# A change to a kernel

A Trainium2 kernel in raw Bass. Each change is traced through the code before it is run; then its result is given, and at the end why.

## The inputs

From the reference program:

~~~python
kernel_name = 'mk_seq_postln_d2_jaxref_r4_633cd6'
~~~

The reference program's inputs, by name, type and shape:

~~~text
L0_attn_x: float32 [4, 1024, 256]
L0_attn_A: float32 [16]
L0_attn_W_b: float32 [16, 256]
L0_attn_b_b: float32 [16]
L0_attn_W_c: float32 [256, 16]
L0_attn_b_c: float32 [256]
L0_attn_D: float32 [256]
L0_attn_W_t: float32 [1, 256]
L0_attn_b_t: float32 [1]
L0_attn_W_o: float32 [256, 256]
L0_attn_b_o: float32 [256]
L0_ffn_Wg: float32 [256, 8]
L0_ffn_W1: float32 [8, 256, 512]
L0_ffn_b1: float32 [8, 512]
L0_ffn_W2: float32 [8, 512, 256]
L0_ffn_b2: float32 [8, 256]
L1_attn_ln_w: float32 [256]
L1_attn_ln_b: float32 [256]
L1_attn_W_qkv: float32 [256, 768]
L1_attn_b_qkv: float32 [768]
L1_attn_W_proj: float32 [256, 256]
L1_attn_b_proj: float32 [256]
L1_ffn_w_gate: float32 [704, 256]
L1_ffn_w_up: float32 [704, 256]
L1_ffn_w_down: float32 [256, 704]
~~~

## The kernel

This version passes the check below. Parts that the changes do not touch are left out, as marked.

~~~python
from contextlib import ExitStack
import numpy as np
import concourse.bass as bass
from concourse import mybir
F32 = mybir.dt.float32
F32R = mybir.dt.float32r
U32 = mybir.dt.uint32
ALU = mybir.AluOpType
ACT = mybir.ActivationFunctionType
AX = mybir.AxisListType
P = 128
B, S, D = 4, 1024, 256
# ... lines 13 to 31 left out
I = 704
# ... lines 33 to 54 left out
    def inc(self, ins, times=1, by=1):
        ins.then_inc(self.sem, by)
        self.seen += times * by
    def wait(self, eng, b, n, ahead=0):
        eng.wait_ge(self.sem, b * self.per + (ahead * self.per + n))
# ... lines 60 to 62 left out
    def inc(self, ins, by=1):
        ins.then_inc(self.sem, by)
        self.seen += by
    def wait(self, eng, n):
        eng.wait_ge(self.sem, n)
def transformer(nc, xT, state_cols, WtT, WbT, Wc4, WoT, Dv, bo, sel, Wg, W1, b1, W2, b2, rev,
                lnw_d, lnb_d, Wqkv, bqkv_d, Wproj, bproj, w_gate, w_up, w_down, ident_d, out):
    ctx = ExitStack()
    with ctx:
# ... lines 72 to 197 left out
        XQ = Pf[0]
        OB = XQ.rearrange("p (t d) -> p t d", t=TT)
        XW = Pf[1][:, TT * D // 2:]
# ... lines 201 to 203 left out
        XM = [XW[:, 2 * D:4 * D], OTf[:, 5 * I:5 * I + 2 * D]]
# ... lines 205 to 231 left out
        flows = dict(
# ... lines 233 to 238 left out
            xq=2, zq=2 + TT, am=2 + TT, xr=2, px=8, xm=2, xp=2, gup=TT, sg=TT, hh=TT, hq=TT, htp=TT, htv=TT, dp=TT, dr=TT,
            outd=16, ahead=0, chain=0,
        )
        F = {k: Flow(sem("f_" + k), v) for k, v in flows.items()}
# ... lines 243 to 403 left out
                    maxima_row(p - 1)
                for p in range(NB, NP):
                    maxima_row(2 * (p - NB) + NB - 1)
                    stack(p)
                    maxima_row(2 * (p - NB) + NB)
                for u in range(2 * (NP - NB) + NB - 1, NU):
                    maxima_row(u)
        @block.gpsimd
        def _(pool):
            pool.memset(ones[:, :], 1.0).then_inc(s_one, 1)
            pool.wait_ge(C["lw"].sem, 1)
            for b in range(2):
                for k in range(2):
                    for t in range(TT):
                        ins = pool.tensor_scalar(lowhot[b][:, k * TT + t, :], lane[:, :], low[:, b, k, t:t + 1],
                                                 token[:, b * TT + t:b * TT + t + 1], ALU.is_equal, ALU.mult)
            C["lh"].inc(ins)
            for q in range(2):
                C[f"mid{q}"].wait(pool, 16 * B // 2)
            pool.wait_ge(C["ix"].sem, 2)
            for k in range(TILES):
                if k >= 3:
                    pool.wait_ge(C["tp"].sem, k - 2)
                for a in range(SA):
                    C[("xa", "xb", "xc")[k % 3]].inc(pool.indirect_dma_start(
                        Xm[k % 3][:, a, :], None, x_mid[:, :], bass.IndirectOffsetOnAxis(idx[:, SA * k + a:SA * k + a + 1], 0)), by=16)
            def fetch(b):
                fetch_slots(b)
                fetch_rows(b)
            def fetch_rows(b):
                F["xin"].inc(pool.dma_start(
                    Xin, x_mid.rearrange("(n p) d -> p n d", p=P)[:, bass.ds(b * TT, TT), :]), by=16)
            def fetch_slots(b):
                F["cp"].inc(pool.tensor_copy(posb[:, :, :], posy[:, bass.ds(b, 1), :, :].rearrange("p o k t -> p (o k) t")))
                F["svc"].inc(pool.tensor_copy(svb[:, :, :], sv[:, bass.ds(b, 1), :, :].rearrange("p o k t -> p (o k) t")))
            def gather(n):
                t, k = n // 2, n % 2
                F[f"gat{t // 2}"].inc(pool.indirect_dma_start(
                    (Y1, Y2)[k][:, t, :], None, y_slot[:, :], bass.IndirectOffsetOnAxis(posb[:, k, t:t + 1], 0)), by=16)
            def residual(b, ahead):
                F["xw"].wait(pool, b, TT, ahead)
                F["xn"].inc(pool.tensor_copy(X[:, :, :], XN))
            def first_keys(b, ahead):
                F["qkv"].wait(pool, b, 4, ahead)
                for row, part in enumerate((Kh[DH:2 * DH, 0, :].bitcast(F32), Kh[DH:2 * DH, 0, :].bitcast(F32), Kl[0][DH:2 * DH, :].bitcast(F32))):
                    at = ROW + row * DH
                    F["kst"].inc(pool.dma_start(Ks[at:at + DH, 0, :].bitcast(F32), part), by=16)
            def value_ones(b, ahead):
                F["xn"].wait(pool, b, 1, ahead)
                F["vm"].inc(pool.memset(V[:, :, :, DH:32], 1.0))
            def sequence(b, more):
                def split_maxima(u):
                    F["neg"].wait(pool, b, u + 1)
                    if u:
                        F["slp"].wait(pool, b, turn_slot(u - 1) + 1)
                    F["nmh"].inc(pool.tensor_copy(NMs[:, :, 0, :], NM[:, u % 2, :, :]))
                    F["nmh"].wait(pool, b, u + 1)
                    F["nms"].inc(pool.tensor_tensor(NMs[:, :, 1, :], NM[:, u % 2, :, :], NMs[:, :, 0, :].bitcast(F32), ALU.subtract))
                for u in range(NU):
                    split_maxima(u)
                    if more and u == FETCH:
                        F["vv"].wait(pool, b, TT)
                        fetch(b + 1)
                        F["cp"].wait(pool, b, 1, 1)
                        F["kst"].wait(pool, b, KST)
                        for k in range(NB):
                            F[f"stk{k}"].wait(pool, b, STK - (0 if k else KST))
                    if more and FETCH <= u < FETCH + TT:
                        gather(u - FETCH)
                    if more and u == UPPER:
                        for k in range(NB):
                            F[f"stk{k}"].wait(pool, b, NP // NB * STK - (0 if k else KST))
                    if more and UPPER <= u < UPPER + TT // 2:
                        for n in range(2):
                            gather(TT + 2 * (u - UPPER) + n)
                w, nb = 2 * D, 2 * D // BLK
                blocks = lambda v: v.rearrange("p (k w) -> p k w", w=BLK)
                spread = lambda v, g: v[:, g * nb:(g + 1) * nb].unsqueeze(2).to_broadcast([P, nb, BLK])
                xq = [XQ[:, (2 + k) * w:(3 + k) * w] for k in range(2)]
                for k in range(2):
                    F["xr"].wait(pool, b, k + 1)
                    F["px"].inc(pool.tensor_tensor(blocks(xq[k]), X[:, 4 + 2 * k:6 + 2 * k, :].rearrange("p t (k w) -> p (t k) w", w=BLK),
                                                   spread(qin, 2 + k), ALU.mult))
                for k in range(2):
                    F["xm"].wait(pool, b, k + 1)
                    F["px"].inc(pool.tensor_scalar(XM[k], XM[k], 1.0, STEP, ALU.max, ALU.mult))
                    F["px"].wait(pool, b, 2 + 3 * k + 1)
                    F["px"].inc(pool.tensor_tensor(xq[k], xq[k], XM[k], ALU.add))
                    F["px"].wait(pool, b, 2 + 3 * k + 2)
                    F["px"].inc(pool.tensor_tensor(xq[k], xq[k], XM[k], ALU.subtract))
                    F["px"].wait(pool, b, 2 + 3 * k + 3)
                    F["xp"].inc(pool.tensor_tensor(blocks(xq[k]), blocks(xq[k]), spread(qsc, 2 + k), ALU.mult))
                if more:
                    F["dr"].wait(pool, b, TT)
                    residual(b, 1)
                    first_keys(b, 1)
                    F["stk0"].wait(pool, b, STK - KST, 1)
                F["xa"].wait(pool, b, TT - 2 + TT // 2)
                F["xd"].wait(pool, b, 2 + TT // 2)
                F["outd"].inc(pool.dma_start(out.rearrange("(n p) d -> p n d", p=P)[:, bass.ds(b * TT, TT), :], OB), by=16)
                F["outd"].wait(pool, b, 16)
                if more:
                    value_ones(b, 1)
            pool.wait_ge(C["py"].sem, 1)
            fetch_slots(0)
            F["cp"].wait(pool, 0, 1)
            pool.wait_ge(C["sta"].sem, 16 * ((TILES + 1) // 2))
            pool.wait_ge(C["stb"].sem, 16 * (TILES // 2))
            pool.wait_ge(s_room, 1)
            for n in range(2 * TT):
                gather(n)
                if n == 1:
                    fetch_rows(0)
            residual(0, 0)
            first_keys(0, 0)
            value_ones(0, 0)
            for b in range(B - 1):
                sequence(b, True)
            sequence(B - 1, False)
            pool.wait_ge(s_one, 1 + 16 * 2 * NB)
        @block.scalar
        def _(act):
            act.preload_act_table_set("natural_log_exp_and_others")
            act.wait_ge(s_const, N_CONST)
            act.wait_ge(C["gt"].sem, 1)
            C["gte"].inc(act.activation(XT[:, 0, 0:HALF], PS[:, 4, :], ACT.Copy))
            act.wait_ge(s_proT, 1)
            C["hm"].inc(act.activation(Hm, PS[:, 7, 0:D], ACT.Copy))
            act.wait_ge(s_proT, 2)
            act.wait_ge(s_pro, 2)
            act.activation(aa.rearrange('p (h n) -> p h n', h=NH), PS[:, 0:2, :], ACT.Exp, scale=-1.0, bias=cols[:, 6:7]).then_inc(s_proA, 1)
            act.activation(bu.rearrange('p (h n) -> p h n', h=NH), PS[:, 2:4, :], ACT.Identity, bias=cols[:, 2:3]).then_inc(s_proA, 1)
            act.wait_ge(C["ht"].sem, 1)
            C["hte"].inc(act.activation(XT[:, 1, 0:D], PS[:, 6, 0:D], ACT.Copy))
            act.wait_ge(C["gw"].sem, 1)
            C["gw"].inc(act.activation(Gm[:, :, D:DW], PS[:, 5, E:E + DC * E].rearrange("p (c e) -> p c e", c=DC), ACT.Copy))
            act.wait_ge(C["hw"].sem, 1)
            for b in range(B):
                ins = act.activation(Hz[32 * b:32 * b + 32, b, D:DW], PS[32 * b:32 * b + 32, 5, 4 * E:5 * E], ACT.Copy)
            C["hw"].inc(ins)
            act.wait_ge(s_scan, 1)
            act.activation(aa[:, :], aa[:, :], ACT.Exp, scale=cols[:, 0:1]).then_inc(s_proA, 1)
            def normalise(h):
                b, q = h // 2, h // 2 % 2
                act.wait_ge(C["ve"].sem, h + 1)
                C["rs"].inc(act.activation(lnv[:, 0, 0:4], ve[:, 0, 0:4], ACT.Ln))
                act.wait_ge(C["rs"].sem, 2 * h + 1)
                C["rs"].inc(act.activation(y0[:, 0, 0:4], lnv[:, 0, 0:4], ACT.Exp, scale=-0.5))
                act.wait_ge(C["nm"].sem, h + 1)
                if b >= 2 and h % 2 == 0:
                    C[f"mid{q}"].wait(act, 16 * (b // 2))
                for t in range(4):
                    C["xn"].inc(act.activation(Xa[q][:, 4 * (h % 2) + t, :], PS[:, 4 * (h % 2) + t, 0:D], ACT.Identity,
                                               scale=rsA[:, 4 * (h % 4) + t:4 * (h % 4) + t + 1],
                                               bias=nmA[:, 4 * (h % 4) + t:4 * (h % 4) + t + 1]))
            for h in range(2 * B):
                normalise(h)
                if h in (4, 7):
                    act.wait_ge(C["df"].sem, 1 + h // 7)
                    C["ee"].inc(act.activation(r1[:, 5, :], r1[:, 4, :], ACT.Exp))
            act.wait_ge(s_late, N_LATE)
            def x_turned(k):
                act.wait_ge(C["tp"].sem, k + 1)
                if k >= 2:
                    act.wait_ge(C["hp"].sem, HC * (k - 1))
                C["te"].inc(act.activation(XTh[k % 2], PS[:, 0, :].rearrange("p (c n) -> p c n", c=DC), ACT.Copy))
            def first_high(k):
                act.wait_ge(C["w1a" if k % 2 == 0 else "w1b"].sem, 16 * (k // 2 + 1))
                if k >= 2:
                    act.wait_ge(C["hp"].sem, HC * (k - 1))
                C["wh"].inc(act.activation(W1h[k % 2], W1t[k % 2], ACT.Copy))
            first_high(0)
            x_turned(0)
            first_high(1)
# ... lines 578 to 619 left out
            def sequence(b, more):
                def evac_o(p):
                    F["pv"].wait(act, b, 2 * KT * (p + 1))
                    F["ov"].inc(act.activation(OP[:, p, :], PS[:, 7, :], ACT.Copy))
                def late_root(i, rows):
                    g = slice(rows[0], rows[-1] + 1)
                    F["vel"].wait(act, b, i + 1)
                    F["rsl"].inc(act.activation(ll[:, g], vl[:, g], ACT.Ln))
                    F["rsl"].wait(act, b, 2 * i + 1)
                    F["rsl"].inc(act.activation(yl[:, g], ll[:, g], ACT.Exp, scale=-0.5))
                def late_rows(i, rows):
                    F["nml"].wait(act, b, i + 1)
                    for t in rows:
                        F["xa"].inc(act.activation((OB if i == 2 else X)[:, t, :], R2[:, t, :], ACT.Identity, scale=rl[:, t:t + 1], bias=nl[:, t:t + 1]))
                qk_evac(b, 0, range(4, 8))
                for t in range(TT):
                    F["vp"].wait(act, b, t + 1)
                    if t == TT // 2:
                        F["xn"].wait(act, b, 1)
                    F["vv"].inc(act.activation(V[:, t, :, 0:DH], PS[:, value_bank(t), 0:D].rearrange("p (h d) -> p h d", d=DH),
                                               ACT.Copy))
                def maxima_rows(u):
                    i = turn_slot(u)
                    F["slp"].wait(act, b, i + 1)
                    if u >= 2:
                        F[f"mrow{u % 2}"].wait(act, b, 16 * 2 * (u // 2))
                    F["mrc"].inc(act.activation(MR[:, u % 2, :], PS[0:2 * TT, slot_bank(i), 0:P], ACT.Copy))
                maxima_rows(0)
                for n in range(NU * KT):
                    F["bp"].wait(act, b, n + 1)
                    if n >= 4:
                        F["pv"].wait(act, b, n - 3)
                    F["ex"].inc(act.activation(weights_of(n), PS[:, 2 * (n % 2):2 * (n % 2) + 2, :], ACT.Exp, scale=0.25))
                    if n > 2 and n % (2 * KT) == 1:
                        evac_o(n // (2 * KT) - 1)
                    for u in range(1, NU):
                        if turn_step(u) == n:
                            maxima_rows(u)
                evac_o(NP - 1)
                if more:
                    ahead_root(b, 1)
                for n in range(TT):
                    F["mp"].wait(act, b, n + 1)
                    for c in range(DC):
                        ins = act.activation(MT[:, c, n * P:(n + 1) * P], PS[:, 4 + n % 2, c * P:(c + 1) * P],
                                             ACT.Identity, bias=bqkv[:, 2 * DC + c:2 * DC + c + 1])
                    F["mt"].inc(ins)
                    if n == TT - 2:
                        late_root(0, halves[0])
                late_rows(0, (2, 3))
                def x_evac(k):
                    F["trp"].wait(act, b, 4 + k + 1)
                    w = 2 - k
                    for t in range(2 * k, 2 * k + w):
                        ins = act.activation(XFh[:, :, t * P:(t + 1) * P],
                                             PS[:, 4 + k, t % 2 * D:(t % 2 + 1) * D].rearrange("p (c n) -> p c n", c=DC), ACT.Copy)
                    F["xt"].inc(ins)
                def magnitude(k, m, z):
                    F["zq"].wait(act, b, k + 1)
                    F["am"].inc(act.activation(m, z, ACT.Abs, scale=1.0 / FINE))
                def silu(t):
                    F["gup"].wait(act, b, t + 1)
                    if t:
                        F["hh"].wait(act, b, t)
                    F["sg"].inc(act.activation(SGb.rearrange("p (a n) -> p a n", a=2), PS[:, 0:2, 0:IH], ACT.Silu))
                def h_evac(t):
                    F["htp"].wait(act, b, t + 1)
                    if t + 3 < TT:
                        n = t + 3
                        F["xl"].inc(act.activation(XFh[:, :, n * P:(n + 1) * P],
                                                   PS[:, 5, D:2 * D].rearrange("p (c n) -> p c n", c=DC), ACT.Copy))
                    if t:
                        F["dp"].wait(act, b, t)
                    act.activation(HT[:, 0:4, :], PS[:, 4, :].rearrange("p (c n) -> p c n", c=4), ACT.Copy)
                    act.activation(HT[:, 4, :], PS[:, 5, 0:P], ACT.Copy)
                    F["htv"].inc(act.activation(HT[0:I - 5 * P, 5, :], PS[0:I - 5 * P, 5, P:2 * P], ACT.Copy))
                w = 2 * D
                magnitude(0, XQ[:, 0:w], XW[:, 0:w])
                x_evac(0)
                late_root(1, halves[1])
                act.preload_act_table_set("silu_and_others")
                late_rows(1, halves[1])
                magnitude(1, XQ[:, w:2 * w], XW[:, 0:w])
                silu(0)
                x_evac(1)
                for k in range(2):
                    F["px"].wait(act, b, k + 1)
                    F["xm"].inc(act.activation(XM[k], XQ[:, (2 + k) * w:(3 + k) * w], ACT.Abs))
                for t in range(TT - 1):
                    magnitude(2 + t, qm_h, qn_h)
                    if t:
                        h_evac(t - 1)
                    silu(t + 1)
                    if more and t in (3, 4):
                        next_rows(b, 1, halves[t - 3])
                    if more and t == 5:
                        next_residual(halves[0])
                h_evac(TT - 2)
                magnitude(1 + TT, qm_h, qn_h)
                if more:
                    turned(b, 1)
                    next_residual(halves[1])
                act.preload_act_table_set("natural_log_exp_and_others")
                if more:
                    F["xw"].wait(act, b, TT, 1)
                    qk_evac(b, 1, (0,))
                h_evac(TT - 1)
                if more:
                    qk_evac(b, 1, (1, 2))
                late_root(2, range(TT))
                if more:
                    qk_evac(b, 1, (3,))
                late_rows(2, halves[1])
            ahead_root(0, 0)
            next_rows(0, 0, range(TT))
            turned(0, 0)
            F["xw"].wait(act, 0, TT)
            qk_evac(0, 0, range(4))
            for b in range(B - 1):
                sequence(b, True)
            sequence(B - 1, False)
        @block.tensor
        def _(pe):
            pe.wait_ge(s_const, N_CONST)
            for b in range(B):
                for c in range(DC):
                    pe.matmul(PS[32 * b:32 * b + 32, 7, 0:D], wc_sb[:, c, :], wo_sb[:, c, :], start=(c == 0), stop=False)
                ins = pe.matmul(PS[32 * b:32 * b + 32, 7, 0:D], sel_sb[:, :], bo_sb[:, :], start=False, stop=True)
            ins.then_inc(s_proT, 1)
            pe.wait_ge(s_pro, 6)
            for c in range(DC):
                for o in range(DC):
                    ins = pe.transpose(PS[:, 4, (c * DC + o) * P:(c * DC + o + 1) * P], Gm[:, c, o * P:(o + 1) * P], ident[:, :])
            C["gt"].inc(ins)
            for c in range(DC):
                ins = pe.matmul(PS[:, 5, 0:E], ones_sq[:, :], wg_sb[:, c, :], start=(c == 0), stop=(c == DC - 1))
            C["wgs"].inc(ins)
            pe.wait_ge(s_wq, 16 * B)
            for m, w in enumerate((wt_sb, wb_sb)):
                for h in range(NH):
                    for c in range(DC):
                        for b in range(B):
                            ins = pe.matmul(PS[32 * b:32 * b + 32, 2 * m + h, :], w[:, c, :],
                                            xTb[b][:, c, h * HALF:(h + 1) * HALF], start=(c == 0), stop=(c == DC - 1),
                                            skip_group_check=True)
            ins.then_inc(s_proT, 1)
            pe.wait_ge(C["hm"].sem, 1)
            for o in range(DC):
                ins = pe.transpose(PS[:, 6, o * P:(o + 1) * P], Hm[:, o * P:(o + 1) * P], ident[:, :])
            C["ht"].inc(ins)
            pe.wait_ge(C["gte"].sem, 1)
            pe.wait_ge(C["wgc"].sem, 1)
            for c in range(DC):
                for o in range(DC):
                    ins = pe.matmul(PS[:, 5, (c + 1) * E:(c + 2) * E], GT[:, c, o, :], wgc[:, o, :], start=(o == 0), stop=(o == DC - 1))
            C["gw"].inc(ins)
            pe.wait_ge(C["hte"].sem, 1)
            pe.wait_ge(C["gw"].sem, 2)
            for o in range(DC):
                ins = pe.matmul(PS[:, 5, 4 * E:5 * E], HmT[:, o, :], wgc[:, o, :], start=(o == 0), stop=(o == DC - 1))
            C["hw"].inc(ins)
            pe.wait_ge(C["hw"].sem, 2)
            pe.wait_ge(s_scan, 2)
            def state_out(h):
                b = h // 2
                if h >= 2:
                    pe.wait_ge(C["lc"].sem, h - 1)
                for q in range(4):
                    if h >= 2:
                        pe.wait_ge(C["xn"].sem, 4 * (h - 2) + q + 1)
                    t = 4 * (h % 2) + q
                    o = PS[:, t, 0:DW]
                    for c in range(DC):
                        pe.matmul(o, xTb[b][:, c, t * P:(t + 1) * P], Gm[:, c, :], start=(c == 0), stop=False)
                    C["l0"].inc(pe.matmul(o, hh_sb[:, t * P:(t + 1) * P], Hz[:, b, :], start=False, stop=True))
            def identities(n, bank):
# ... lines 796 to 895 left out
            def sequence(b, more):
# ... lines 897 to 1034 left out
                XQv = XQ.rearrange("p (t d) -> p t d", t=TT)
# ... lines 1036 to 1104 left out
        def _(dve):
# ... lines 1106 to 1252 left out
            dve.sem_inc(C["py"].sem, 1)
# ... lines 1254 to 1391 left out
            def sequence(b, more):
# ... lines 1393 to 1435 left out
                    negated_maxima(u)
                F["xn"].wait(dve, b, 1)
                for t in range(TT):
                    ins = dve.scalar_tensor_tensor(X[:, t, :], X[:, t, :], 2.0, bproj_sb[:, :], ALU.mult, ALU.add)
                F["x2"].inc(ins)
                if more:
                    for g in range(TT // 2):
                        combine(b, 1, step, (2 * g, 2 * g + 1))
                    ahead_variance(step)
                def proj_add(n):
                    F["pr"].wait(dve, b, n + 1)
                    if n == 0:
                        F["x2"].wait(dve, b, 1)
                    F["rr"].inc(dve.tensor_tensor(R2[:, n, :], PS[:, 6 + n % 2, 0:D], X[:, n, :], ALU.add))
                def ffn_add(t):
                    F["dp"].wait(dve, b, t + 1)
                    F["dr"].inc(dve.tensor_tensor(R2[:, t, :], PS[:, 6 + t % 2, 0:D], X[:, t, :], ALU.add))
                for n in range(TT):
                    i, qh = n // 2, n % 2
                    F["op"].wait(dve, b, i + 1)
                    heads = PS[:, 2 * (i % 2):2 * (i % 2) + 2, :].rearrange("p k (h q c) -> p (k h) q c", q=2, c=32)
                    if n:
                        F["on"].wait(dve, b, n)
                    link(dve.reciprocal(rc[:, qh, :], heads[:, :, qh, DH]))
                    if n >= 2:
                        F["mp"].wait(dve, b, n - 1)
                    F["on"].inc(dve.tensor_tensor(ON[n % 2].rearrange("p (h d) -> p h d", d=DH), heads[:, :, qh, 0:DH],
                                                  rc[:, qh, :].unsqueeze(2).to_broadcast([P, HEADS, DH]), ALU.mult))
                    if n >= 2:
                        proj_add(n - 2)
                    if n == 6:
                        late_variance(0, late_statistics("rr", n - 3), halves[0])
                    elif n >= 3:
                        late_statistics("rr", n - 3)
                late_scale(0, halves[0])
                late_own(X, (0, 1))
                Xf = X[:, :, :].rearrange("p t d -> p (t d)")
                w = 2 * D
                nb = w // BLK
                x_of = lambda g: Xf[:, g * w:(g + 1) * w]
                b_of = lambda g: slice(g * nb, (g + 1) * nb)
                def quant_x(g, meanwhile):
                    if g:
                        F["xa"].wait(dve, b, 2 * g)
                        F["xq"].wait(dve, b, g)
                    else:
                        F["xd"].wait(dve, b, 2)
                    block_scales(x_of(g), P, w, b_of(g), link)
                    F["xq"].inc(round_blocks(b, g, x_of(g), w, b_of(g), XQ[:, g * w:(g + 1) * w], XW[:, 0:w], XQ[:, g * w:(g + 1) * w],
                                             link, meanwhile))
                def maxima_x(g):
                    F["xa"].wait(dve, b, 2 * g)
                    link(dve.tensor_reduce(qmx[:, b_of(g)], x_of(g).rearrange("p (k w) -> p k w", w=BLK), AX.X, ALU.max,
                                           apply_absolute_value=True))
                def scales_x(g):
                    link(dve.tensor_scalar(qsc[:, b_of(g)], qmx[:, b_of(g)], 1.0 / 6.0, 1e-12, ALU.mult, ALU.max))
                    link(dve.tensor_scalar(qmx[:, b_of(g)], qsc[:, b_of(g)], 1.0 + 2.0 ** -22, None, ALU.mult))
                    F["xr"].inc(dve.reciprocal(qin[:, b_of(g)], qmx[:, b_of(g)]))
                def x_low(t):
                    if t < 2:
                        F["xt"].wait(dve, b, 4 + 1)
                        at = slice(0, 2 * P)
                        src = PS[:, 4, :].rearrange("p (t c n) -> p c t n", t=2, c=DC)
                        split = lambda v: v[:, :, at].rearrange("p c (t n) -> p c t n", t=2)
                    else:
                        if t == 2:
                            F["xt"].wait(dve, b, 4 + 2)
                        else:
                            F["htv"].wait(dve, b, t - 2)
                        at = slice(t * P, (t + 1) * P)
                        src = PS[:, 5, (t > 2) * D:(t > 2) * D + D].rearrange("p (c n) -> p c n", c=DC)
                        split = lambda v: v[:, :, at]
                    F["xlo"].inc(dve.tensor_tensor(split(XFl), src, split(XFh).bitcast(F32), ALU.subtract))
                def sixth():
                    proj_add(TT - 2)
                    late_statistics("rr", TT - 3)
                F["mp"].wait(dve, b, TT - 1)
                quant_x(0, sixth)
                proj_add(TT - 1)
                late_statistics("rr", TT - 2)
# ... lines 1516 to 1525 stand in the diff
                                                  SGb.rearrange("p (a n) -> p a n", a=2), ALU.mult))
                    F["hh"].wait(dve, b, t + 1)
# ... lines 1528 to 1533 stand in the diff
                            late_statistics("dr", t - 3)
                    def room():
                        if t + 2 < TT:
                            x_low(t + 2)
                        if t:
                            F["htp"].wait(dve, b, t)
                    F["hq"].inc(round_blocks(b, 2 + t, Hb, I, h_b, HQ, qn_h, qm_h, link, meanwhile, room))
                    if more and t == 2:
                        ahead_norm(b, 1, step)
                ffn_add(TT - 2)
                late_statistics("dr", TT - 3)
                late_statistics("dr", TT - 2)
                if more:
                    F["htp"].wait(dve, b, TT)
                    qk_low(b, 1, (0, 1))
                ffn_add(TT - 1)
                late_variance(2, late_statistics("dr", TT - 1), range(TT))
                if more:
                    qk_low(b, 1, (2,))
                F["xa"].wait(dve, b, TT - 2)
                late_scale(2, range(TT))
                if more:
                    qk_low(b, 1, (3,))
                late_own(OB, halves[0])
                assert links[0] == CHAIN, links
                assert not more or steps[0] == AHEAD, steps
            first = [0]
            step = linked(0, "ahead", first)
            for g in range(TT // 2):
                combine(0, 0, step, (2 * g, 2 * g + 1))
            ahead_variance(step)
            ahead_norm(0, 0, step)
            F["nm"].wait(dve, 0, 1)
            for t in range(TT):
                F["xw"].inc(dve.tensor_scalar(XN[:, t, :], R[:, t, :], rstd[:, 0, t:t + 1], nmr[:, 0, t:t + 1], ALU.mult, ALU.add))
            qk_low(0, 0, range(4))
            for b in range(B - 1):
                sequence(b, True)
            sequence(B - 1, False)
        assert all(f.seen in (f.per, 2 * f.per, B * f.per) for f in F.values())
def kernel(L0_attn_x, L0_attn_A, L0_attn_W_b, L0_attn_b_b, L0_attn_W_c, L0_attn_b_c, L0_attn_D, L0_attn_W_t,
           L0_attn_b_t, L0_attn_W_o, L0_attn_b_o, L0_ffn_Wg, L0_ffn_W1, L0_ffn_b1, L0_ffn_W2, L0_ffn_b2,
           L1_attn_ln_w, L1_attn_ln_b, L1_attn_W_qkv, L1_attn_b_qkv, L1_attn_W_proj, L1_attn_b_proj,
           L1_ffn_w_gate, L1_ffn_w_up, L1_ffn_w_down):
    import concourse.bacc as bacc
    from concourse.bass_utils import run_bass_kernel_spmd
    f = lambda a: np.asarray(a)
    chunks = lambda a: f(a).reshape(-1, P).T
    zeros = lambda *s: np.zeros(s, np.float32)
    pad = lambda a: np.tile(np.concatenate([np.broadcast_to(f(a), (N,)), zeros(N)]), B)
    first = np.tile(np.concatenate([zeros(N), np.ones(N, np.float32)]), B)
    arrays = dict(
        xT=f(L0_attn_x).reshape(B * S, D).T,
        state_cols=np.stack([pad(L0_attn_A), pad(L0_attn_b_t), pad(L0_attn_b_b), first], 1),
        WtT=np.repeat(f(L0_attn_W_t).T, 32, 1),
        WbT=np.concatenate([f(L0_attn_W_b).T, zeros(D, N)], 1),
        Wc4=np.concatenate([f(L0_attn_W_c), f(L0_attn_b_c)[:, None], zeros(D, N - 1)], 1),
        WoT=f(L0_attn_W_o).T,
        Dv=chunks(L0_attn_D),
        bo=f(L0_attn_b_o)[None],
        sel=np.eye(32, dtype=np.float32)[N:N + 1],
        Wg=f(L0_ffn_Wg),
        W1=f(L0_ffn_W1),
        b1=chunks(L0_ffn_b1),
        W2=f(L0_ffn_W2),
        b2=f(L0_ffn_b2),
        rev=np.tile(np.arange(E, 0, -1, dtype=np.float32), (P, TT)),
        lnw_d=chunks(L1_attn_ln_w),
        lnb_d=chunks(L1_attn_ln_b),
        Wqkv=f(L1_attn_W_qkv),
        bqkv_d=chunks(L1_attn_b_qkv),
        Wproj=f(L1_attn_W_proj),
        bproj=f(L1_attn_b_proj)[None],
        w_gate=f(L1_ffn_w_gate),
        w_up=f(L1_ffn_w_up),
        w_down=f(L1_ffn_w_down),
        ident_d=np.eye(P, dtype=np.float32),
    )
    arrays = {k: np.ascontiguousarray(v) for k, v in arrays.items()}
    nc = bacc.Bacc("TRN2", target_bir_lowering=False, num_devices=1)
# ... lines 1614 to 1618 left out
~~~

## The check

Each version is built for the chip and then run in the instruction-level simulator with its race detector on. The run must end, and the outputs must be finite and agree with the reference within bounds. A version can fail by a data race, a semaphore race, a deadlock, NaN or inf, wrong values, a read of memory that it has not written, or a refusal by the build. The simulator fills memory that was never written with NaN and refuses most reads of bytes that still belong to an earlier tile.

## Change 1, to the kernel above

~~~diff
--- before.py
+++ after.py
@@ -1516,10 +1516,7 @@
                 late_variance(1, late_statistics("rr", TT - 1), halves[1])
                 x_low(0)
                 late_scale(1, halves[1])
-                quant_x(1, lambda: maxima_x(2))
-                scales_x(2)
-                maxima_x(3)
-                scales_x(3)
+                quant_x(1, lambda: None)
                 for t in range(TT):
                     F["sg"].wait(dve, b, t + 1)
                     F["hh"].inc(dve.tensor_tensor(Hb.rearrange("p (a n) -> p a n", a=2), PS[:, 2:4, 0:IH],
@@ -1528,6 +1525,9 @@
                     h_b = slice(0, I // BLK)
                     block_scales(Hb, P, I, h_b, link)
                     def meanwhile():
+                        if t < 2:
+                            maxima_x(2 + t)
+                            scales_x(2 + t)
                         if t >= 2:
                             ffn_add(t - 2)
                         if t >= 3:
~~~

### Trace

1. The diff, in order.
 - Hunk 1: in the vector `sequence`, `quant_x(1, lambda: maxima_x(2))`, `scales_x(2)`, `maxima_x(3)`, `scales_x(3)` become `quant_x(1, lambda: None)`. It touches `qmx`, `qsc`, `qin`, waits on `xa`, and both increments of `xr`.
 - Hunk 2: in `meanwhile()` of the FFN loop, `maxima_x(2 + t)` and `scales_x(2 + t)` are added for t = 0 and 1. `xr` 1 is now raised inside iteration t = 0 and `xr` 2 inside iteration t = 1.

2. Do the counts still match? `scales_x` raises `xr` once per call, twice per batch, and the flow is `xr=2`. The linked instructions are one in `maxima_x` and two in `scales_x`, for g = 2 and 3 as before. So `assert links[0] == CHAIN` sees the same total, provided the left-out `round_blocks` calls `meanwhile` once, as its other uses suggest. The build checks stay satisfied.

3. Do the moved calls clobber the block columns of iteration t? `h_b` is `slice(0, I // BLK)`, covering 704 elements' worth of blocks. `b_of(2)` starts at 2*512 = 1024 elements' worth of blocks, and `b_of(3)` at 1536. The slices of `qmx`, `qsc` and `qin` are disjoint for any such BLK, so columns raise no conflict.

4. Are the rows of X ready? `maxima_x(2)` waits `xa` 4 and `maxima_x(3)` waits `xa` 6. The scalar engine raises `xa` twice in `late_rows(0, (2, 3))` and four times in `late_rows(1, halves[1])`, which makes 6, all before `silu(0)`. The waits travel with the calls and are met. `ffn_add` starts at t = 2 and writes R2, reading X only, so it disturbs nothing here.

5. Who consumes `xr`? The pool queue in `sequence`: `for k in range(2): F["xr"].wait(pool, b, k + 1)` then `F["px"].inc(...)`. For b = 0, `px` 1 needs `xr` 1 and `px` 2 needs `xr` 2. The remaining `px` increments come in the second pool loop, after both, so nothing else can bring `px` to 2.

6. Who consumes `px`? The scalar queue, after `silu(0)` and `x_evac(1)`: `for k in range(2): F["px"].wait(act, b, k + 1)` followed by the `xm` activation. For k = 1 it waits `px` 2. Only after that does `for t in range(TT - 1)` start, with `magnitude(2 + t, qm_h, qn_h)` and then `silu(t + 1)`. Hence `am` 3 and `sg` 2 both lie behind `px` 2 in the scalar queue. The Trainium skill (the TensorE page) gives ScalarE and VectorE strict FIFO queues, so no later activation can pass that wait.

7. Vector queue by hand for b = 0.
 - t = 0: `F["sg"].wait(dve, b, 1)` is met by `silu(0)`. `hh` becomes 1, `block_scales` runs, and `round_blocks(b, 2, ...)` runs with `meanwhile`, raising `xr` to 1. The pool does its k = 0 product, `px` is 1, and the scalar engine does `xm` 1. It then blocks on `px` 2.
 - Inside the same `round_blocks` the magnitudes `qm_h` come from `magnitude(2, ...)`, the third `am`. Its body is left out, so the point where it waits is not shown.
 - Supposing it did not block there at all, t = 1 begins with `F["sg"].wait(dve, b, t + 1)`, that is `sg` 2. This line is printed, and it stands ahead of the t = 1 `meanwhile` that would raise `xr` to 2.

8. Can the circle be broken? `xr` 2 needs the vector engine past `sg` 2; `sg` 2 needs `silu(1)`; `silu(1)` sits behind the scalar wait on `px` 2; `px` 2 needs the pool past `xr` 2. The waits use `b * per + n`, so in batch 0 no earlier increment supplies them. No other printed line increments `xr` or `sg`. The circle closes.

9. Was the old order free of it? There `scales_x(3)` preceded the t loop, so `xr` reached 2 before the vector engine waited on any `sg`. The removed block carried exactly that ordering.

10. Weighing. Operands, rows, columns and counts hold. The cycle of vector, scalar and pool queues is met in batch 0 on every schedule, with no dependence on timing. Forecast: the run stops with the vector engine stuck at or before `sg` 2, the scalar engine at `px` 2 and the pool at `xr` 2, a deadlock.

Verdict before the run: it deadlocks (chance of passing: 2 in 100).

### Result

The version deadlocked.

~~~text
DeadlockException: Deadlock detected!
simulate(): machine quiescent with 18 timeline(s) still parked — deadlock:
  core 0 I-10248: parked on SemWait { wait: SyncWait { sync_type: semaphore, id: 180, ant_name: Some("f_hq"), wait_mode: sem_ge_imm, wait_value: Some(1), wait_reg: None }, receive_overhead_ns: 12 }
  core 0 I-1229: parked on SemWait { wait: SyncWait { sync_type: semaphore, id: 144, ant_name: Some("f_qkv"), wait_mode: sem_ge_imm, wait_value: Some(10), wait_reg: None }, receive_overhead_ns: 0 }
  core 0 I-19032: parked on SemWait { wait: SyncWait { sync_type: semaphore, id: 172, ant_name: Some("f_am"), wait_mode: sem_ge_imm, wait_value: Some(3), wait_reg: None }, receive_overhead_ns: 7 }
  core 0 I-2213: parked on SemWait { wait: SyncWait { sync_type: semaphore, id: 173, ant_name: Some("f_xr"), wait_mode: sem_ge_imm, wait_value: Some(2), wait_reg: None }, receive_overhead_ns: 35 }
[cut]
~~~

## Trying a fix

Steps 6 to 8 found it. The pool is parked on `f_xr` 2; `f_am` 3 is likely the vector wait inside `round_blocks`, behind scalar's `px` 2, whose line is cut. Each `xm` must follow its iteration's `magnitude`; `xm` 2 also follows `h_evac(0)`, which `x_low(3)` awaits.

~~~diff
--- before.py
+++ after.py
@@ -703,11 +703,11 @@
                 silu(0)
                 x_evac(1)
-                for k in range(2):
-                    F["px"].wait(act, b, k + 1)
-                    F["xm"].inc(act.activation(XM[k], XQ[:, (2 + k) * w:(3 + k) * w], ACT.Abs))
                 for t in range(TT - 1):
                     magnitude(2 + t, qm_h, qn_h)
                     if t:
                         h_evac(t - 1)
+                    if t < 2:
+                        F["px"].wait(act, b, t + 1)
+                        F["xm"].inc(act.activation(XM[t], XQ[:, (2 + t) * w:(3 + t) * w], ACT.Abs))
                     silu(t + 1)
                     if more and t in (3, 4):
~~~

`am` 3 and `sg` 2 no longer stand behind `px` 2, so the vector engine reaches the t = 1 `meanwhile` and raises `xr` 2. `xm` still rises twice per batch. The remaining risk is left-out code: the tensor queue's waits on `xp`, and other uses of the bytes of `XM`, which now live longer. Tile 4 is evacuated only in `h_evac(1)`, so the later `xp` is likely still in time; a pass is favoured. Chance of passing: 82 in 100.

The patched version passed the check.

The pass confirms that moving both `xm` into the loop cures the deadlock; the patched version was not run on a chip. "Each `xm` must follow its iteration's `magnitude`" is too strong: the pool, parked on `xr` 2, had passed `xr` 1, so `xm` 1 could have stayed before the loop. The same order at t = 1 puts `xr` 2 ahead of the wait on `am` 4, so `xm` 2 needs `magnitude(2, ...)` and `silu(1)` ahead of it, but not its own iteration's `magnitude(3, ...)`. The position against `x_low(3)` guessed at left-out lines. `silu(1)`, which stood behind both `xm`, now stands behind `xm` 1 alone; `silu(2)` still stands behind both.

## Why change 1 failed

In an in-order queue, a wait holds back everything behind it; here the scalar wait on `px` 2 held back `magnitude(2, ...)` and `silu(1)`, on which its own count depends. The order comes from the code and from the strict FIFO that the Trainium skill's TensorE page gives ScalarE and VectorE. Before the change, `scales_x(3)` stood ahead of the vector t loop, which kept the scalar loop of `px` waits safe. A chip would hang too; not run.

The trace in hindsight. Steps 5, 6 and 8 decided it. Step 7 left open where `round_blocks` waits for `am`; the message likely settles the first stop, in iteration t = 0 and after `xr` 1 was raised. The `sg` 2 link is real, but the vector engine likely stopped before reaching it, and step 10's "at or before `sg` 2" covers both.

Step 4 is false in "reading X only": `ffn_add` also reads `PS[:, 6 + t % 2, 0:D]`; the result does not depend on it. Steps 2 and 7 rested on the left-out `round_blocks`. The patched version passed, so the run showed no second fault behind this one.

To carry over. When a semaphore increment moves later in one engine's queue, follow its consumers through every queue and check that none of them holds back an instruction for which the moved increment, or anything now ahead of it in its own queue, waits.
